# A change to a kernel

A Trainium2 kernel in raw Bass. Each change is traced through the code before it is run; then its result is given, and at the end why.

## The inputs

From the reference program:

~~~python
kernel_name = 'mk_gnn_preln_d4_gnn_r16_819a9d'
~~~

The reference program's inputs, by name, type and shape:

~~~text
x: float32 [6250, 96]
src: int32 [100000]
dst: int32 [100000]
edge_attr_32: float32 [100000, 32]
edge_type_8: int32 [100000]
L0_gnn_We: float32 [32, 96]
L0_gnn_be: float32 [96]
L0_gnn_W1: float32 [96, 96]
L0_gnn_b1: float32 [96]
L0_gnn_W2: float32 [96, 96]
L0_gnn_b2: float32 [96]
L0_gnn_gamma: float32 [96]
L0_gnn_beta: float32 [96]
L1_gnn_t_emb: float32 [1, 384]
L1_gnn_W1: float32 [96, 96]
L1_gnn_b1: float32 [96]
L1_gnn_W2: float32 [96, 96]
L1_gnn_b2: float32 [96]
L1_gnn_We: float32 [384, 96]
L1_gnn_be: float32 [96]
L2_gnn_weights: float32 [2, 8, 8, 12, 12]
L2_gnn_loop_w: float32 [2, 96, 96]
L2_gnn_bias: float32 [2, 96]
~~~

## The kernel

This version passes the check below. Parts that the changes do not touch are left out, as marked.

~~~python
import concourse.bass as bass
from concourse import mybir
from contextlib import ExitStack
F32, I32 = mybir.dt.float32, mybir.dt.int32
F16, BF16, F8 = mybir.dt.float16, mybir.dt.bfloat16, mybir.dt.float8e4
U8, U16 = mybir.dt.uint8, mybir.dt.uint16
ALU, ACT = mybir.AluOpType, mybir.ActivationFunctionType
X = mybir.AxisListType.X
P = 128
N, D, E = 6250, 96, 100000
NB = -(-N // P)
LAST = N - (NB - 1) * P
W = NB * D
ED = 32
RELS, BASES = 8, 8
SUB = D // BASES
# ... lines 17 to 20 left out
EC = E // P
ER = E - EC * P
ECP = EC + 1
CH = 71
NCH = EC // CH
assert NCH * CH == EC and NCH % 2 == 1
MC = 11
MCH = EC // MC
RING_S = 4
assert MCH * MC == EC and MCH % RING_S == RING_S - 1
# ... lines 31 to 37 stand in the diff
RW = 4 + D
RS = D + 1
SW = 2
BANK = 512
CB = BANK // D
# ... lines 43 to 47 left out
ZEROS = 80
WEIGHTS = 4 + 2 * (BASES + 2) + 4 + 4 + 4 + 2
SB = 7
SG = NB // SB
# ... lines 52 to 54 left out
QC = 44
QCHUNKS = -(-ECP // QC)
CHUNK = tuple(min(QC, ECP - i * QC) for i in range(QCHUNKS))
PAIR_COLS = ECP // 2
ODD = 64
KEYS = ODD + NB
WIDE_END = 4 * SG
HERE_PAIRS = 330
KEY_BUFS, SAME_BUFS = 2, 2
# ... lines 64 to 69 left out
PAIRS = 1152
PER_SLOT = 12
PAIR_RING = 12
HERE = 6
IN_FLIGHT = 3
LAG = 2
# ... lines 76 to 99 left out
        before, per = self.kept.pop()
        self.value = before + per * trips
def build(nc, x, src, dst, edge_attr_32, edge_type_8, L0_gnn_We, L0_gnn_be, L0_gnn_W1, L0_gnn_b1,
# ... lines 103 to 105 left out
    with ctx:
        ctx.enter_context(nc.allow_non_contiguous_dma("small weights, transposed on the way"))
        def sb(name, shape, dt=F32):
            return ctx.enter_context(nc.sbuf_tensor(name, shape, dt))
        def sem(name):
            return ctx.enter_context(nc.semaphore(name))
        rec_dst = nc.dram_tensor("rec_dst", (P * T, RW), I32).ap()
        rec_src = nc.dram_tensor("rec_src", (P * T, SW), I32).ap()
# ... lines 114 to 121 left out
        rec_dst_rows = rec_dst.rearrange("(p t) w -> p (t w)", p=P)
        rec_src_rows = rec_src.rearrange("(p t) w -> p (t w)", p=P)
# ... lines 124 to 127 left out
        tab = sb("own_term", [P, W])
        hT_whole = sb("h_transposed", [P, NB * P])
# ... lines 130 to 140 left out
        def halves(a, lo, n):
            return a[:, lo:lo + (n + 1) // 2].bitcast(BF16)[:, 0:n]
# ... lines 143 to 159 left out
        low, high = flat[:, 0:ECP].bitcast(I32), flat[:, ECP:2 * ECP].bitcast(I32)
        low_t, high_t = hT_whole[:, 0:ECP].bitcast(I32), hT_whole[:, ECP:2 * ECP].bitcast(I32)
        cell_counts = hT_whole[0:NB, 0:SG * ECP].rearrange("p (g c) -> p g c", g=SG)
        counts_pairs = hT_whole[:, 0:SG * ECP].rearrange("p (g q e) -> p g q e", g=SG, e=2)
        ends_here = acc[:, 0:HERE_PAIRS * WIDE_END // 2]
        ends_there = flat[:, 0:(PAIR_COLS - HERE_PAIRS) * WIDE_END // 2]
        pair_ends = [(0, HERE_PAIRS, halves(ends_here, 0, HERE_PAIRS * WIDE_END)
# ... lines 167 to 172 stand in the diff
        at_place = at_sel + 2 * QC * SG
        place_f = hT_whole[:, at_place:at_place + QC]
        place_i = hT_whole[:, at_place + QC:at_place + 2 * QC].bitcast(I32)
        place_h = hT_whole[:, at_place + 2 * QC:at_place + 3 * QC].bitcast(I32)
        at_keys = at_place + 3 * QC
        KEY_ROOM = QC // 2 * P * 3 // 2
        key_room = [h[:, 0:KEY_ROOM], hT_whole[:, at_keys:at_keys + KEY_ROOM]]
        key_pair = [halves(a, 0, QC // 2 * P)[0:KEYS, :] for a in key_room]
        key_each = [halves(a, QC // 2 * P // 2, QC * P)[0:KEYS, :].rearrange("p (q e n) -> p q e n", e=2, n=P)
                    for a in key_room]
# ... lines 183 to 189 stand in the diff
        ZW = RW * T // ZEROS
        zeros = rec_flat[:, RING_S * MC * ED:RING_S * MC * ED + ZW]
        BT = -(-PAIR_COLS // P)
        block_rows = halves(rec_flat, RING_S * MC * ED + ZW, 2 * BT * P)
        assert ZW * ZEROS == RW * T and ZW >= ECP and RING_S * MC * ED + ZW + BT * P <= SLOTS * GT * RW
        stage_flat = stage_room
        stage = stage_flat[:, 0:RING_S * MC * RW].bitcast(I32).rearrange("p (s c w) -> p s c w", s=RING_S, c=MC)
        stage_src = stage_flat[:, 0:2 * CH * SW].bitcast(I32).rearrange("p (s c w) -> p s c w", s=2, c=CH)
        stage_pos_flat = sb("staged_record_rows", [P, 2 * CH], I32)
# ... lines 199 to 245 left out
        before = sb("before", [P, P])
# ... lines 247 to 253 left out
        after = sb("after", [P, 4 * P], BF16)
# ... lines 255 to 274 left out
        we_diag = sb("We_diag", [P, 4 * D])
        w1a = sb("L0_W1", [D, D])
        w2a = sb("L0_W2", [D, D])
        w1b = sb("L1_W1", [D, D])
        w2b = sb("L1_W2", [D, D])
        cols = sb("L0_columns", [D, 4])
        rw = [sb(f"relation_W{i}", [D, RELS * D]) for i in range(2)]
        lw = [sb(f"loop_W{i}", [D, D]) for i in range(2)]
        bias2 = sb("L2_bias", [P, 2, D])
        be_row = sb("be_row", [P, D])
        b1_row = sb("L1_b1_row", [P, D])
        b2_row = sb("L1_b2_row", [P, D])
        be1_row = sb("L1_be_row", [P, D])
        t_rep = sb("t_emb_rep", [P, 3, P])
        t_col = sb("t_emb_col", [P, 3])
        we1 = sb("L1_We", [P, 3, D])
# ... lines 291 to 293 left out
        tot = sb("tot", [P, NB])
        tot_i = sb("tot_i", [P, NB], I32)
        ends = sb("ends", [P, NB])
# ... lines 297 to 316 left out
        WORDS_T = 1 + PER_SLOT // 6
        dve_words = loc_dst[0:1, 0:GROUPS * WORDS_T].bitcast(I32)
        dve_word = dve_words.rearrange("a (s w) -> a s w", w=WORDS_T)
        slot_base = loc_dst[0:1, GROUPS * WORDS_T:GROUPS * (WORDS_T + 1)].bitcast(I32)
        assert GROUPS * (WORDS_T + 1) <= T <= 1024 and PER_SLOT <= 16 and NB <= 64
# ... lines 322 to 329 stand in the diff
        tbank, pbank, part = banks[0:2], banks[2:4], banks[4:8]
        cell_sums = psum[:, :].rearrange("p (b n) -> p b n", n=BANK)
        HALF = GC // 2
        message_bank = psum[:, 6 * BANK:8 * BANK]
        message_sums = message_bank.rearrange("p (i w) -> p i w", w=P)[:, :, 0:RS]
        assert GT * P == 2 * BANK and RS <= P and CELLS + 1 < 512 and IN_FLIGHT <= 4 and 2 * PER_SLOT <= 24 and 3 * GT <= 24
# ... lines 336 to 338 left out
        HALF_CHUNK = QC // 2
# ... lines 340 to 345 left out
        weights_in = sem("weights_in")
        memset_done = sem("memset_done")
        rec_zero = sem("rec_zero")
# ... lines 349 to 374 left out
        ends_kept = sem("ends_kept")
        keys_zero = sem("keys_zero")
        ends_lo_ready = sem("ends_lo_ready")
        block_T_ready = sem("block_T_ready")
        same_ps = sem("same_ps")
        same_sb = sem("same_sb")
        places_ps = sem("places_ps")
        rows_made = sem("rows_made")
# ... lines 383 to 389 left out
        idx_in = [sem(f"idx_in{i}") for i in range(SLOTS)]
# ... lines 391 to 427 left out
        rows_free = sem("rows_free")
# ... lines 429 to 464 left out
        def by_node(s, lo=0, hi=NB):
# ... lines 466 to 474 left out
        def values_of(eng, a, lo, n, least, most):
            return nc.values_load_multi_w_load_instructions(
                a[0:1, bass.ds(lo, n)], engines=(eng.engine,), min_val=least, max_val=most,
                skip_runtime_bounds_check_because="the tables are bounded when they are made")[1]
# ... lines 479 to 483 left out
        def _(sp):
            for name, a in (("dst", dst), ("src", src), ("type", edge_type_8)):
                sp.dma_start(ints[name][:, 0:EC], a[0:EC * P].rearrange("(p c) -> p c", p=P)).then_inc(edges_in, 16)
# ... lines 487 to 492 stand in the diff
            ea_cols = edge_attr_32[0:EC * P, :].rearrange("(p c) f -> p (c f)", p=P)
            def load_ea(slot, at, read):
                if read is not None:
                    sp.wait_ge(ea_read, read)
# ... lines 497 to 523 stand in the diff
                    load_ea(slot, n * (MC * ED), RING_S * i + slot + 1)
            for slot in range(MCH % RING_S):
                n = MCH - MCH % RING_S + slot
                load_ea(slot, n * MC * ED, n - RING_S + 1)
            sp.wait_ge(ea_read, MCH - RING_S + 1)
            sp.dma_start(ea_in[0:ER, RING_S - 1, 0:ED], edge_attr_32[EC * P:E, :]).then_inc(ea_arrived[RING_S - 1], 16)
            sp.wait_ge(table_ready, 1)
            sp.dma_start(table_rows, tab[:, :]).then_inc(table_out, 16)
# ... lines 532 to 535 left out
            def load_records(G, g):
                sp.wait_ge(rec_free, G + 1)
                sp.dma_start(rec_in[:, g, :, :].rearrange("p t w -> p (t w)"),
                             rec_dst_rows[:, bass.ds(G * (GT * RW), GT * RW)]).then_inc(rec_arrived[g], 16)
# ... lines 540 to 545 left out
            for G in range(SLOTS, WORD_ROUNDS * SLOTS):
                load_records(G, G % SLOTS)
                if at < T:
                    load_words(1 if at < PHASES[1][1] else 2, at, at + WORDS)
                    at += WORDS
            with sp.Fori(0, ROUNDS - WORD_ROUNDS) as it:
# ... lines 552 to 561 stand in the diff
                    sp.wait_ge(rel_a, r + 1)
                    sp.wait_ge(rel_b, r + 1)
                    sp.dma_start(table_rel_rows[:, b, :], rel_st[r % REL]).then_inc(rel_out[r % REL], 16)
                stage_rows(first, lambda t: row_rel[:, bass.ds(t, GT)])
# ... lines 566 to 569 left out
            with sp.If(over_most == 0):
                def load_slots(n, source):
                    for c in range(SG):
# ... lines 573 to 577 left out
                        sp.dma_start(slots[c].bitcast(U8), source(c)).then_inc(counts_in[c], 16)
# ... lines 579 to 591 left out
            with sp.Else():
                for k in range(2):
                    sp.wait_ge(table_ready, 2 + k)
                    sp.dma_start(table_rows, tab[:, :]).then_inc(table_out, 16)
# ... lines 596 to 599 left out
                for name, a in (("dst", dst), ("src", src)):
                    sp.dma_start(ints[name][:, 0:EC], a[0:EC * P].rearrange("(p c) -> p c", p=P)).then_inc(edges_again, 16)
                    sp.dma_start(ints[name][0:ER, EC:ECP], a[EC * P:E].rearrange("(p c) -> p c", c=1)).then_inc(edges_again, 16)
# ... lines 603 to 605 left out
                sp.dma_start(tile_rows[:, :], rec_src_rows).then_inc(by_src_in, 16)
                sp.wait_ge(by_src_in, 16)
                with sp.Fori(0, STEPS) as k:
                    sp.wait_ge(table_ready, k + 4)
                    sp.dma_start(table_rows, tab[:, :]).then_inc(table_out, 16)
# ... lines 611 to 616 left out
        def _(pool):
            made = 0
# ... lines 619 to 625 left out
            pool.wait_ge(consts, made)
# ... lines 627 to 644 left out
            const(nc.gpsimd.iota(col_no[:, :], pattern=[[1, GC]], base=0, channel_multiplier=0,
                                 allow_small_or_imprecise_dtypes=True))
            assert made == CONSTS
# ... lines 648 to 654 stand in the diff
            at = bass.IndirectOffsetOnAxis
            def scatter_dst(slot, number):
                pool.wait_ge(staged, number)
                begin()
# ... lines 659 to 661 left out
            pool.wait_ge(rec_zero, 16 * (ZEROS + 2))
            with pool.Fori(0, MCH // RING_S) as i:
# ... lines 664 to 670 left out
            def gather(g, source, index, width=D):
                for j in range(GT):
                    pool.indirect_dma_start(out=rows[:, g, j, 0:D], out_offset=None, in_=source,
                                            in_offset=at(ap=index(g, j), axis=0)).then_inc(gathered[g], 16)
            pool.wait_ge(table_out, 16)
            with pool.Fori(0, ROUNDS) as it:
                for g in range(SLOTS):
                    pool.wait_ge(rec_arrived[g], 16 * (it + 1))
                    pool.wait_ge(rows_free, (it * SLOTS + g + 1) * GT)
# ... lines 680 to 690 stand in the diff
                gather_all(table_rel, first)
            pool.wait_ge(flag_ready, 1)
            over_most = pool.value_load(flag[0:1, 0:1], min_val=0, max_val=1)
            with pool.If(over_most == 0):
                for l in range(2):
                    gather_relations(l, (1 + l) * ROUNDS)
            with pool.Else():
                for n in range(2):
                    pool.wait_ge(table_out, 16 * (2 + n))
                    gather_all(table, (1 + n) * ROUNDS)
# ... lines 701 to 717 left out
                with pool.Fori(0, STEPS) as k:
                    pool.wait_ge(table_out, 16 * (k + 4))
                    begin()
                    gather_all(table, (k + 5) * ROUNDS)
        @block.scalar
        def _(act):
# ... lines 724 to 729 stand in the diff
            for e in range(2):
                at_e = e * BT * P
# ... lines 732 to 735 left out
            for e in range(2):
                at_e = e * BT * P
                act.dma_start(block_dram[e * PAIR_COLS:e * PAIR_COLS + whole, :].rearrange("(j c) p -> c j p", c=P),
# ... lines 739 to 745 left out
            def load_blocks(i):
                q0, n = i * (QC // 2), CHUNK[i] // 2
                for e in range(2):
                    first = e * PAIR_COLS + q0
                    act.dma_start(key_pair[i % KEY_BUFS][e * ODD:e * ODD + NB, 0:n * P],
                                  block_dram[first:first + n, :].rearrange("(a c) p -> a (c p)", a=1)
                                  .broadcast_to([NB, n * P])).then_inc(block_row_in[i % KEY_BUFS], 16)
            act.wait_ge(keys_zero, 1)
            act.wait_ge(blocks_out, 64)
            load_blocks(0)
            for g in range(SG):
# ... lines 757 to 767 stand in the diff
                    w = min(4, CHUNK[i] - 4 * j) * P
                    act.wait_ge(same_ps, n + 1)
                    nc.scalar.activation(same[n % SAME_BUFS][:, 0:w], same_bank[n % SAME_BUFS][:, 0:w], ACT.Relu,
                                         bias=minus_one[:, 0:1]).then_inc(same_sb, 1)
            def keep_edges(slot, n, scattered_before=None):
                act.wait_ge(ea_read, n + 1)
                nc.scalar.copy(eaT[:, 0:2 * P], edge_T[:, 0:2 * P])
                nc.scalar.copy(eaT[0:3 * ED, 2 * P:3 * P], edge_T[0:3 * ED, 2 * P:3 * P]).then_inc(ea_kept, 1)
                if scattered_before is not None:
                    act.wait_ge(scattered[slot], scattered_before)
                act.wait_ge(ea_out, n + 1)
                for k in range(3):
                    m = min(4, MC - 4 * k)
                    last = nc.scalar.copy(stage[:, slot, 4 * k:4 * k + m, 4:RW].bitcast(F32),
                                          edge_out[k][:, 0:m * D].rearrange("p (c f) -> p c f", f=D))
                last.then_inc(ea_used, 1)
            def put_together(slot, at_col):
                nc.scalar.copy(stage[:, slot, :, 0:1], srow[:, bass.ds(at_col, MC)].unsqueeze(2))
                nc.scalar.copy(stage[:, slot, :, 1:2], rrow[:, bass.ds(at_col, MC)].unsqueeze(2))
                nc.scalar.copy(stage[:, slot, :, 2:3].bitcast(F32), dloc[:, bass.ds(at_col, MC)].unsqueeze(2))
                nc.scalar.copy(stage[:, slot, :, 3:4].bitcast(F32), sloc[:, bass.ds(at_col, MC)].unsqueeze(2))
                nc.scalar.copy(stage_pos[:, slot, :], record_row[:, bass.ds(at_col, MC)]).then_inc(staged, 1)
            def places_found(i):
                keep_same(i)
                act.wait_ge(places_ps, i + 1)
# ... lines 793 to 805 stand in the diff
            keep_edges(3, 3)
            put_together(3, 3 * MC)
            places_found(1)
            for s in range(1, QN):
                places_found(s + 1)
                for slot in range(RING_S):
                    keep_edges(slot, RING_S * s + slot, s * (16 * MC))
                    put_together(slot, (RING_S * s + slot) * MC)
# ... lines 814 to 819 left out
            nc.scalar.copy(eaT[0:ED, 0:ER], edge_T[0:ED, 0:ER]).then_inc(ea_kept, 1)
# ... lines 821 to 835 left out
            def keep_cells(row, parity):
                ends = limits_of(act, cell_ends, row * SG, SG, 1, PAIRS + PAIR_RING)
                for g in range(SG):
# ... lines 839 to 841 left out
                    act.wait_ge(pairs_done, ends[g])
# ... lines 843 to 861 left out
            def keep_transposed(n):
                for q in range(NT):
                    act.wait_ge(hT_ps, n * NT + q + 1)
                    w = min(4, NB - 4 * q) * P
                    nc.scalar.copy(hT[:, q * BANK:q * BANK + w], tbank[q % 2][0:D, 0:w]).then_inc(hT_sb, 1)
            keep_transposed(0)
            for q in range(NT):
# ... lines 869 to 871 left out
                nc.scalar.activation(hT[:, at_q], part[q % 2][0:D, 0:w], ACT.Relu, bias=cols[:, 0:1]).then_inc(mlp_hid, 1)
                act.wait_ge(mlp_ps2, q + 1)
                nc.scalar.activation(hT[:, at_q], part[2 + q % 2][0:D, 0:w], ACT.Identity, bias=cols[:, 1:2]).then_inc(mlp_out, 1)
# ... lines 875 to 887 left out
            def transform(l):
                std_at = {PARTS[0][0] + 8: 1, PARTS[0][0] + 16: 2}
                for lo, hi in PARTS:
# ... lines 891 to 895 left out
                    for b in range(lo, hi):
# ... lines 897 to 902 left out
                        pair = part if r % 2 else pbank
                        if b < FIRST:
                            nc.scalar.copy(rel_st[r % REL][:, 4 * D:8 * D], pair[1][:, 0:4 * D]).then_inc(rel_b, 1)
                        nc.scalar.copy(rel_st[r % REL][:, 0:4 * D], pair[0][:, 0:4 * D]).then_inc(rel_a, 1)
            def silu():
                for p, (lo, hi) in enumerate(PARTS):
                    act.wait_ge(silu_in, p + 1)
                    nc.scalar.activation(acc[:, lo * D:hi * D], tab[:, lo * D:hi * D], ACT.Sigmoid).then_inc(silu_out, 1)
# ... lines 911 to 985 left out
        def _(pe):
            pe.sem_inc(rows_free, SLOTS * GT)
# ... lines 988 to 1034 left out
            pe.wait_ge(weights_in, 16 * WEIGHTS)
            def find_places(i):
                first, groups = i * (QC // 4), -(-CHUNK[i] // 4)
                pair, each = key_pair[i % KEY_BUFS], key_each[i % KEY_BUFS]
                pe.wait_ge(block_T_ready, i + 1)
                def compare(j):
                    w = min(4, CHUNK[i] - 4 * j)
                    if j >= SAME_BUFS:
                        pe.wait_ge(same_sb, first + j - SAME_BUFS + 1)
                    bank = same_bank[(first + j) % SAME_BUFS]
                    nc.tensor.matmul(bank[:, 0:w * P], ident16[:, :], after[:, 0:w * P], start=True, stop=False,
                                     skip_group_check=True)
                    for q in range(2 * j, 2 * j + w // 2):
                        last = nc.tensor.matmul(bank[:, 2 * (q - 2 * j) * P:2 * (q - 2 * j + 1) * P], pair[:, q * P:(q + 1) * P],
                                                each[:, q, :, :].rearrange("p e n -> p (e n)"), start=False, stop=True,
                                                skip_group_check=True)
                    last.then_inc(same_ps, 1)
                for j in range(SAME_BUFS):
                    compare(j)
                if i:
                    pe.wait_ge(rows_made, i)
                for j in range(groups):
                    pe.wait_ge(same_sb, first + j + 1)
                    for q in range(2 * j, 2 * j + min(4, CHUNK[i] - 4 * j) // 2):
                        lo, _, ends = pair_ends[0 if i * (QC // 2) + q < HERE_PAIRS else 1]
                        nc.tensor.matmul(place_of(2 * q, WIDE_END), pair[:, q * P:(q + 1) * P],
                                         ends[0:KEYS, i * (QC // 2) + q - lo, :, :, :].rearrange("p e h g -> p (e h g)"),
                                         start=True, stop=False, skip_group_check=True)
                        for c in (2 * q, 2 * q + 1):
                            last = nc.tensor.matmul(place_of(c, SG), same[(first + j) % SAME_BUFS][:, (c - 4 * j) * P:(c - 4 * j + 1) * P],
                                                    of_group[:, i * QC + c, :], start=False, stop=True,
                                                    skip_group_check=True)
                    if j + SAME_BUFS < groups:
                        compare(j + SAME_BUFS)
                last.then_inc(places_ps, 1)
            def edges_of(n, used):
# ... lines 1071 to 1078 stand in the diff
            pe.wait_ge(ge_ready, 1)
            for half in range(2):
                last = nc.tensor.matmul(part[half][0:1, 0:T // 2], ones[0:NB, 0:1],
                                        tile_ge[:, half * (T // 2):(half + 1) * (T // 2)], start=True, stop=True)
            last.then_inc(off_ready, 1)
            find_places(1)
            pe.wait_ge(tiles_known, 1)
            for s in range(1, QN):
                find_places(s + 1)
# ... lines 1088 to 1092 left out
            nc.tensor.transpose(edge_T[0:ED, 0:ER], ea_in[0:ER, RING_S - 1, 0:ED], ident[0:ER, 0:ER]).then_inc(ea_read, 1)
# ... lines 1094 to 1115 left out
            def targets_of(G, pairs):
                lo = 0 if pairs else ROW - 1
                v = values_of(pe, pe_words, G * ROW + lo, ROW - lo, 0, (1 << 24) - 1)
                known = "the tables are bounded when they are made"
# ... lines 1120 to 1126 left out
            def sum_messages(g, G, at):
                pe.wait_ge(sums_kept, G + 1)
# ... lines 1129 to 1132 left out
                pe.wait_ge(onehot_ready, G + 1)
                pe.wait_ge(msg_ready, G + 1)
                for j in range(GT):
                    nc.tensor.matmul(message_bank[:, bass.ds(at[j], RS)], onehot[:, g % 2, j * P:(j + 1) * P], rows[:, g, j, :],
                                     start=False, stop=True, skip_group_check=True).then_inc(rows_free, 1)
# ... lines 1138 to 1152 left out
            at_round = 0
            for rounds, _ in PHASES:
                with pe.Fori(0, rounds) as it:
                    for g in range(SLOTS):
                        G = (it + (LAG + at_round)) * SLOTS + g
# ... lines 1158 to 1211 left out
            def sum_slot(g, G):
                pe.wait_ge(onehot_ready, G + 1)
                pe.wait_ge(tile_added, G - GROUPS + 1)
                for j in range(GT):
                    nc.tensor.matmul(tile_sum(g, j), onehot[:, g % 2, j * P:(j + 1) * P], rows[:, g, j, 0:D],
                                     start=True, stop=True).then_inc(rows_free, 1)
# ... lines 1218 to 1226 left out
            def transform(l):
                for p, (lo, hi) in enumerate(PARTS):
# ... lines 1229 to 1236 left out
                    for b in range(lo, hi):
# ... lines 1238 to 1242 left out
                        pair = part if r % 2 else pbank
# ... lines 1244 to 1355 left out
        def _(dve):
# ... lines 1357 to 1364 left out
            V.memset(zeros, 0.0).then_inc(memset_done, 1)
# ... lines 1366 to 1377 left out
            V.memset(stage_flat[:, 0:2 * RELS * D], 0.0).then_inc(memset_done, 1)
# ... lines 1379 to 1447 left out
            then(V.tensor_tensor_scan(cell_end[:, :], cell_tot[:, :], zeros[0:NB, 0:SG], 0.0, ALU.add, ALU.add))
            then(V.tensor_tensor(cell_end[:, :], cell_end[:, :], cell_tot[:, :], ALU.subtract))
            dve.wait_ge(endT_ready, 1)
            then(V.tensor_copy(endT[:, :], tbank[1][0:NB, 0:1]))
            then(V.tensor_tensor(totT[:, :], endT[:, :], totT[:, :], ALU.subtract))
            then(V.tensor_scalar(totT[:, :], totT[:, :], float(P), None, ALU.mult))
            then(V.tensor_scalar(cell_end[:, :], cell_end[:, :], totT[:, 0:1], None, ALU.add))
# ... lines 1455 to 1467 stand in the diff
                dve.wait_ge(block_row_in[i % KEY_BUFS], 32 * (i // KEY_BUFS + 1))
                for e in range(2):
                    on = slice(e * ODD, e * ODD + NB)
                    last = V.tensor_scalar(each[on, 0:n, e, :], pair[on, 0:n * P].rearrange("p (q n) -> p q n", n=P),
                                           key_no[on, 0:1], None, ALU.is_equal)
                then(last)
                V.tensor_scalar(pair[:, 0:n * P], pair[:, 0:n * P], key_no[0:KEYS, 0:1], None,
                                ALU.is_equal).then_inc(block_T_ready, 1)
            def record_rows(i):
                n, c0 = CHUNK[i], i * QC
                dve.wait_ge(places_ps, i + 1)
                for half in range(2):
                    lo, hi = half * HALF_CHUNK, min(n, (half + 1) * HALF_CHUNK)
                    at_half = place_banks[half][:, 0:(hi - lo) * 2 * SG]
                    last = V.tensor_tensor(picked[:, lo:hi, :, :], at_half.rearrange("p (c h g) -> p c h g", h=2, g=SG),
                                           of_group[:, c0 + lo:c0 + hi, :].unsqueeze(2).broadcast_to([P, hi - lo, 2, SG]), ALU.mult)
                then(last)
                then(V.tensor_reduce(place_f[:, 0:n], picked[:, 0:n, :, :].rearrange("p c h g -> p c (h g)"), X, ALU.add))
                then(V.tensor_scalar(place_i[:, 0:n], place_f[:, 0:n], -1.0, -1.0, ALU.mult, ALU.add))
                then(V.tensor_scalar(place_h[:, 0:n], place_i[:, 0:n], 7, None, ALU.logical_shift_right))
# ... lines 1488 to 1498 stand in the diff
                then(V.memset(tiles_dst[:, :].bitcast(F32), 0.0))
                then(V.tensor_scalar(tiles_dst[:, :], tiles_dst[:, :], float(NB), None, ALU.add))
                for half in range(2):
                    lo = PADT + half * (T // 2)
                    then(V.tensor_scalar(tiles_dst[0:1, lo:lo + T // 2], part[half][0:1, 0:T // 2], float(NB - 1), None, ALU.min))
# ... lines 1504 to 1544 left out
            dve.wait_ge(weights_in, 16 * WEIGHTS)
# ... lines 1546 to 1548 left out
            V.tensor_tensor(blocks(tab), blocks(h), by_feature(be_row[:, :], NB), ALU.add).then_inc(table_ready, 1)
# ... lines 1550 to 1575 left out
            for i in range(3):
                of = slice(i * TAKE, (i + 1) * TAKE)
                then(V.tensor_scalar(cell_lim[:, :], cell_pairs[:, :], -float(i * TAKE), None, ALU.add))
                V.tensor_tensor(cell_ge, tile_no[:, 0:TAKE].unsqueeze(1).broadcast_to([NB, SG, TAKE]),
                                cell_lim[:, :].unsqueeze(2).broadcast_to([NB, SG, TAKE]), ALU.is_ge).then_inc(cell_ge_ready, 1)
# ... lines 1581 to 1615 left out
            paired = slice(LAG * SLOTS, GROUPS)
# ... lines 1617 to 1624 left out
            then(V.memset(psum[:, 0:6 * BANK], 0.0))
            then(V.memset(acc_and_n[:, :], 0.0))
            dve.sem_inc(sums_kept, 1)
            dve.sem_inc(pairs_known, 1)
            def make_onehot(g, G, places_of):
                dve.wait_ge(rows_free, (G + SLOTS - 1) * GT)
# ... lines 1631 to 1644 stand in the diff
                dve.wait_ge(rows_free, G * GT + (GT + SLOTS * GT))
# ... lines 1646 to 1656 stand in the diff
                    i = k % PAIR_RING
                    t = nc.s_assert_within(first + ((v[1 + k // 6] >> (4 * (k % 6))) & 15), 0, T - 1,
                                           skip_runtime_bounds_check_because=known) if k else first
                    dve.wait_ge(pairs_done, lo + k + 1)
                    V.tensor_scalar(code_oh[i], col_no[:, :], group_base[:, bass.ds(lo + k, 1)], src_col[:, bass.ds(t, 1)],
                                    ALU.add, ALU.is_equal)
                    V.tensor_scalar(place_oh[i], place_no[:, :], idx_all[:, bass.ds(t, 1), 3].bitcast(F32), None,
                                    ALU.is_equal).then_inc(pair_ready, 1)
            def records_read(G):
                dve.wait_ge(onehot_ready, G + 1)
# ... lines 1667 to 1672 left out
            for g in range(SLOTS):
                G = (LAG - 1) * SLOTS + g
                add_messages(LAG - 1, g)
                records_read(G)
                if g < SLOTS - 1:
                    add_sums(G)
            at_round, lo = 0, 0
            for n, (rounds, hi) in enumerate(PHASES):
                dve.wait_ge(idx_all_in[n], 16 * (1 if n == 0 else (hi - lo) // WORDS))
                word = [idx_all[:, lo:hi, w] for w in range(4)]
                then(V.scalar_tensor_tensor(src_col[:, lo:hi], word[0], float(P), word[2].bitcast(F32), ALU.mult, ALU.add))
                then(V.scalar_tensor_tensor(src_col[:, lo:hi], word[3].bitcast(F32), -float(P * NB), src_col[:, lo:hi],
                                            ALU.mult, ALU.add))
# ... lines 1686 to 1693 stand in the diff
            dve.wait_ge(pairs_done, PAIRS + PAIR_RING)
            dve.wait_ge(cells_free, CELLS + IN_FLIGHT)
            dve.wait_ge(sums_kept, T // GT + 1)
            then(V.tensor_copy(deg["dst"][:, :], acc_and_n[:, :].rearrange("p (b w) -> p b w", w=RS)[:, :, D]))
            def sum_edges(first, places_of):
                def slot_onehot(it, g):
                    make_onehot(g, (it + first) * SLOTS + g, places_of(it * (SLOTS * GT) + g * GT))
                def add_slot(it, g):
                    A = (it + (first - ROUNDS)) * SLOTS + g
                    of = values_of(dve, tiles_dst, it * (SLOTS * GT) + (g * GT + PADT), GT, 0, NB - 1)
                    dve.wait_ge(rows_free, (it + first) * (SLOTS * GT) + (g + 1 + SLOTS) * GT)
# ... lines 1705 to 1730 left out
            for q in range(NT):
                w = min(P * 4, N - q * BANK)
                dve.wait_ge(mlp_out, q + 1)
                V.bn_stats(bstats[:, q, :], hT[:, q * BANK:q * BANK + w]).then_inc(dve_step, 1)
# ... lines 1735 to 1742 left out
            V.tensor_tensor(bcol[:, 2:3], cols[:, 3:4], bcol[:, 3:4], ALU.subtract).then_inc(bn_in, 1)
# ... lines 1744 to 1764 left out
            def projected(n, to, scale, row, each=0):
                for q in range(NQ):
# ... lines 1767 to 1769 left out
                    if scale is not None:
                        V.tensor_tensor(blocks(to, q), p, by_node(scale, CB * q, CB * q + m), ALU.mult).then_inc(proj_used, 1)
                    else:
                        V.tensor_tensor(blocks(to, q), p, by_feature(row, m), ALU.add).then_inc(proj_used, 1)
# ... lines 1774 to 1815 left out
            with dve.If(over_most == 0):
                def split(c):
# ... lines 1818 to 1820 left out
                    V.tensor_tensor(zc[:, :, D:2 * D], a, zc[:, :, 0:D], ALU.subtract).then_inc(z_ready, 1)
# ... lines 1822 to 1922 left out
            with dve.Else():
# ... lines 1924 to 1928 left out
                for n, row in ((0, b1_row), (1, b2_row)):
# ... lines 1930 to 1934 left out
                    to = tab if n else acc
# ... lines 1936 to 2003 left out
~~~

## The check

Each version is built for the chip and then run in the instruction-level simulator with its race detector on. The run must end, and the outputs must be finite and agree with the reference within bounds. A version can fail by a data race, a semaphore race, a deadlock, NaN or inf, wrong values, a read of memory that it has not written, or a refusal by the build. The simulator fills memory that was never written with NaN and refuses most reads of bytes that still belong to an earlier tile.

## Change 1, to the kernel above

~~~diff
--- before.py
+++ after.py
@@ -31,7 +31,7 @@
 GT = 8
 SLOTS = 4
 T = 832
-assert T >= E // P + NB and T % (GT * SLOTS) == 0
+assert T >= E // P + NB and T % (2 * GT * SLOTS) == 0
 ROUNDS = T // (GT * SLOTS)
 PADT = GT
 GROUPS = T // GT
@@ -167,6 +167,7 @@
                       .rearrange("p (q e h g) -> p q e h g", e=2, h=2, g=SG)),
                      (HERE_PAIRS, PAIR_COLS, halves(ends_there, 0, (PAIR_COLS - HERE_PAIRS) * WIDE_END)
                       .rearrange("p (q e h g) -> p q e h g", e=2, h=2, g=SG))]
+        pieces = [(0, QC // 2, 0), (QC // 2, HERE_PAIRS, 0), (HERE_PAIRS, PAIR_COLS, 1)]
         same = [halves(hT_whole, i * BANK // 2, BANK) for i in range(SAME_BUFS)]
         at_sel = SAME_BUFS * BANK // 2
         picked = hT_whole[:, at_sel:at_sel + 2 * QC * SG].rearrange("p (c h g) -> p c h g", h=2, g=SG)
@@ -183,7 +184,7 @@
         assert SG * ECP <= NB * P and at_keys + KEY_ROOM <= NB * P and KEY_ROOM <= W and len(key_room) == KEY_BUFS
         onehot = sb("onehot", [P, 2, GT * P])
         degree_rows = onehot[0:TURNS, 0, 0:BANK]
-        idx_st = sb("staged_rows", [P, SLOTS, GT], I32)
+        idx_st = sb("staged_rows", [P, 2, SLOTS, GT], I32)
         rec_in = sb("records_in", [P, SLOTS, GT, RW], I32)
         rec_flat = rec_in[:, :, :, :].rearrange("p s t w -> p (s t w)").bitcast(F32)
         ea_in = rec_flat[:, 0:RING_S * MC * ED].rearrange("p (s w) -> p s w", s=RING_S)
@@ -322,8 +323,7 @@
         minus_one = sb("minus_one", [P, 1])
         most = sb("most", [P, 1])
         flag = sb("flag", [1, 1], I32)
-        f1 = sb("L3_factor", [P, NB])
-        f2 = sb("L3_last_factor", [P, NB])
+        f1, f2 = tot, ends
         psum = ctx.enter_context(nc.psum_tensor("bank", [P, 8 * BANK], F32))
         banks = [psum[:, i * BANK:(i + 1) * BANK] for i in range(8)]
         wide = banks[0:4]
@@ -487,6 +487,11 @@
             sp.wait_ge(edges_set, 1)
             for name, a in (("dst", dst), ("src", src), ("type", edge_type_8)):
                 sp.dma_start(ints[name][0:ER, EC:ECP], a[EC * P:E].rearrange("(p c) -> p c", c=1)).then_inc(edges_in, 16)
+            sp.wait_ge(memset_done, 1)
+            for k in range(ZEROS):
+                sp.dma_start(rec_dst_rows[:, k * ZW:(k + 1) * ZW], zeros.bitcast(I32)).then_inc(rec_zero, 16)
+            for k in range(2):
+                sp.dma_start(rec_src_rows[:, k * T:(k + 1) * T], zeros[:, 0:T].bitcast(I32)).then_inc(rec_zero, 16)
             sp.wait_ge(memset_done, 2)
             sp.dma_start(blocks(xs)[:, 0:NB - 1, :], x[0:(NB - 1) * P, :].rearrange("(b p) f -> p b f", p=P)).then_inc(x_in, 16)
             sp.dma_start(blocks(xs)[0:LAST, NB - 1, :], x[(NB - 1) * P:N, :]).then_inc(x_in, 16)
@@ -497,27 +502,6 @@
                 sp.dma_start(ea_in[:, slot, :], ea_cols[:, bass.ds(at, MC * ED)]).then_inc(ea_arrived[slot], 16)
             for n in range(RING_S):
                 load_ea(n, n * MC * ED, None)
-            for j in range(4):
-                sp.dma_start(we_diag[j * ED:(j + 1) * ED, j * D:(j + 1) * D], L0_gnn_We).then_inc(weights_in, 16)
-            for l in range(2):
-                for b in range(BASES):
-                    to = rw[l][b * SUB:(b + 1) * SUB, :].rearrange("i (r c) -> i r c", r=RELS)[:, :, b * SUB:(b + 1) * SUB]
-                    sp.dma_start(to, L2_gnn_weights[l, :, b, :, :].rearrange("r i o -> i r o")).then_inc(weights_in, 16)
-                sp.dma_start(lw[l][:, :], L2_gnn_loop_w[l, :, :]).then_inc(weights_in, 16)
-                sp.dma_start(bias2[:, l, :], L2_gnn_bias[l:l + 1, :].broadcast_to([P, D])).then_inc(weights_in, 16)
-            for to, a in ((w1a, L0_gnn_W1), (w2a, L0_gnn_W2), (w1b, L1_gnn_W1), (w2b, L1_gnn_W2)):
-                sp.dma_start(to[:, :], a).then_inc(weights_in, 16)
-            for j, a in enumerate((L0_gnn_b1, L0_gnn_b2, L0_gnn_gamma, L0_gnn_beta)):
-                sp.dma_start(cols[:, j:j + 1], a.rearrange("(p c) -> p c", c=1)).then_inc(weights_in, 16)
-            for to, a in ((be_row, L0_gnn_be), (b1_row, L1_gnn_b1), (b2_row, L1_gnn_b2), (be1_row, L1_gnn_be)):
-                sp.dma_start(to[:, :], a.rearrange("(a f) -> a f", a=1).broadcast_to([P, D])).then_inc(weights_in, 16)
-            sp.dma_start(we1[:, :, :], L1_gnn_We.rearrange("(c p) f -> p c f", p=P)).then_inc(weights_in, 16)
-            sp.dma_start(t_col[:, :], L1_gnn_t_emb.rearrange("a (c p) -> p (a c)", p=P)).then_inc(weights_in, 16)
-            sp.wait_ge(memset_done, 2)
-            for k in range(ZEROS):
-                sp.dma_start(rec_dst_rows[:, k * ZW:(k + 1) * ZW], zeros.bitcast(I32)).then_inc(rec_zero, 16)
-            for k in range(2):
-                sp.dma_start(rec_src_rows[:, k * T:(k + 1) * T], zeros[:, 0:T].bitcast(I32)).then_inc(rec_zero, 16)
             with sp.Fori(0, MCH // RING_S - 1) as i:
                 for slot in range(RING_S):
                     n = RING_S * (i + 1) + slot
@@ -552,10 +536,17 @@
                 for g in range(SLOTS):
                     load_records((it + WORD_ROUNDS) * SLOTS + g, g)
             def stage_rows(first, source):
-                with sp.Fori(0, ROUNDS) as it:
+                def stage_round(it, half, earlier):
                     for g in range(SLOTS):
-                        sp.wait_ge(rows_free, ((first + it) * SLOTS + g + 1) * GT)
-                        sp.dma_start(idx_st[:, g, :], source(it * (SLOTS * GT) + g * GT)).then_inc(idx_in[g], 16)
+                        sp.wait_ge(rows_free, ((first + it) * SLOTS + g + 1 - SLOTS) * GT)
+                        if earlier:
+                            sp.wait_ge(idx_in[g], (first - ROUNDS + it) * 16)
+                        sp.dma_start(idx_st[:, half, g, :], source(it * (SLOTS * GT) + g * GT)).then_inc(idx_in[g], 16)
+                stage_round(0, 0, False)
+                stage_round(1, 1, True)
+                with sp.Fori(0, ROUNDS // 2 - 1) as pair:
+                    for half in range(2):
+                        stage_round(2 * pair + 2 + half, half, True)
             def relation_rows(l, first):
                 for b in range(NB):
                     r = l * NB + b
@@ -648,7 +639,7 @@
             nc.gpsimd.memset(key_room[0], 0.0)
             nc.gpsimd.memset(ends_here, 0.0)
             nc.gpsimd.memset(ends_there, 0.0).then_inc(keys_zero, 1)
-            pool.wait_ge(ends_lo_ready, 2 * len(pair_ends))
+            pool.wait_ge(ends_lo_ready, 2 * len(pieces))
             nc.gpsimd.memset(key_room[1], 0.0).then_inc(keys_zero, 1)
             def begin():
                 pool.sem_inc(begun, 1)
@@ -680,11 +671,14 @@
                     begin()
                     gather(g, table, lambda g, j: rec_in[:, g, j, 0:1])
             def gather_all(source, first):
-                with pool.Fori(0, ROUNDS) as it:
-                    for g in range(SLOTS):
-                        pool.wait_ge(idx_in[g], (first - ROUNDS + it + 1) * 16)
-                        begin()
-                        gather(g, source, lambda g, j: idx_st[:, g, j:j + 1])
+                with pool.Fori(0, ROUNDS // 2) as pair:
+                    for half in range(2):
+                        it = 2 * pair + half
+                        for g in range(SLOTS):
+                            pool.wait_ge(idx_in[g], (first - ROUNDS + it + 1) * 16)
+                            pool.wait_ge(rows_free, ((first + it) * SLOTS + g + 1) * GT)
+                            begin()
+                            gather(g, source, lambda g, j: idx_st[:, half, g, j:j + 1])
             def gather_relations(l, first):
                 for j in range(REL):
                     pool.wait_ge(rel_out[j], 16 * (((l + 1) * NB + REL - 1 - j) // REL))
@@ -724,6 +718,23 @@
             def std(number, lo=0, hi=NB):
                 act.wait_ge(std_in, number)
                 nc.scalar.sqrt(rstd[:, lo:hi], rstd[:, lo:hi]).then_inc(std_out, 1)
+            act.wait_ge(memset_done, 2)
+            for j in range(4):
+                act.dma_start(we_diag[j * ED:(j + 1) * ED, j * D:(j + 1) * D], L0_gnn_We).then_inc(weights_in, 16)
+            for l in range(2):
+                for b in range(BASES):
+                    to = rw[l][b * SUB:(b + 1) * SUB, :].rearrange("i (r c) -> i r c", r=RELS)[:, :, b * SUB:(b + 1) * SUB]
+                    act.dma_start(to, L2_gnn_weights[l, :, b, :, :].rearrange("r i o -> i r o")).then_inc(weights_in, 16)
+                act.dma_start(lw[l][:, :], L2_gnn_loop_w[l, :, :]).then_inc(weights_in, 16)
+                act.dma_start(bias2[:, l, :], L2_gnn_bias[l:l + 1, :].broadcast_to([P, D])).then_inc(weights_in, 16)
+            for to, a in ((w1a, L0_gnn_W1), (w2a, L0_gnn_W2), (w1b, L1_gnn_W1), (w2b, L1_gnn_W2)):
+                act.dma_start(to[:, :], a).then_inc(weights_in, 16)
+            for j, a in enumerate((L0_gnn_b1, L0_gnn_b2, L0_gnn_gamma, L0_gnn_beta)):
+                act.dma_start(cols[:, j:j + 1], a.rearrange("(p c) -> p c", c=1)).then_inc(weights_in, 16)
+            for to, a in ((be_row, L0_gnn_be), (b1_row, L1_gnn_b1), (b2_row, L1_gnn_b2), (be1_row, L1_gnn_be)):
+                act.dma_start(to[:, :], a.rearrange("(a f) -> a f", a=1).broadcast_to([P, D])).then_inc(weights_in, 16)
+            act.dma_start(we1[:, :, :], L1_gnn_We.rearrange("(c p) f -> p c f", p=P)).then_inc(weights_in, 16)
+            act.dma_start(t_col[:, :], L1_gnn_t_emb.rearrange("a (c p) -> p (a c)", p=P)).then_inc(weights_in, 16)
             act.wait_ge(blocks_ps, 1)
             whole = PAIR_COLS // P * P
             left = PAIR_COLS - whole
@@ -757,11 +768,15 @@
                 act.wait_ge(ends_ready, g + 1)
                 nc.scalar.copy(counts_pairs[ODD:KEYS, g, :, :], counts_pairs[0:NB, g, :, :]).then_inc(ends_kept, 1)
             act.wait_ge(ends_kept, SG)
-            for lo, hi, pe_ in pair_ends:
+            def high_ends(piece):
+                lo, hi, n = piece
+                q0, _, ends = pair_ends[n]
                 for e in range(2):
                     on = slice(e * ODD, e * ODD + NB)
-                    nc.scalar.activation(pe_[on, :, e, 0, :], counts_pairs[on, :, lo:hi, e].rearrange("p g q -> p q g"),
+                    nc.scalar.activation(ends[on, lo - q0:hi - q0, e, 0, :],
+                                         counts_pairs[on, :, lo:hi, e].rearrange("p g q -> p q g"),
                                          ACT.Identity, scale=-1.0).then_inc(ends_kept, 1)
+            high_ends(pieces[0])
             def keep_same(i):
                 for j in range(-(-CHUNK[i] // 4)):
                     n = i * (QC // 4) + j
@@ -793,13 +808,17 @@
                 if i + KEY_BUFS < QCHUNKS:
                     load_blocks(i + KEY_BUFS)
                 act.wait_ge(rows_made, i + 1)
-            act.wait_ge(memset_done, 2)
             keep_edges(0, 0)
-            keep_edges(1, 1)
+            keep_same(0)
+            high_ends(pieces[1])
+            high_ends(pieces[2])
+            act.wait_ge(rows_made, 1)
+            put_together(0, 0)
+            act.wait_ge(places_ps, 1)
+            load_blocks(2)
             act.wait_ge(keys_zero, 2)
             load_blocks(1)
-            places_found(0)
-            put_together(0, 0)
+            keep_edges(1, 1)
             put_together(1, MC)
             keep_edges(2, 2)
             put_together(2, 2 * MC)
@@ -1071,8 +1090,8 @@
                 edge_product(n % RING_S, n, (n // RING_S + 1) * 16)
                 edge_product_end(n, used)
             edges_of(0, None)
+            find_places(0)
             edges_of(1, 1)
-            find_places(0)
             edges_of(2, 2)
             edges_of(3, 3)
             pe.wait_ge(ea_used, 4)
@@ -1455,13 +1474,17 @@
             for g in range(SG):
                 V.tensor_tensor_scan(cell_counts[:, g, :], cell_counts[:, g, :], zeros[0:NB, 0:ECP],
                                      cell_end[:, g:g + 1], ALU.add, ALU.add).then_inc(ends_ready, 1)
-            for n, (lo, hi, ends_) in enumerate(pair_ends):
+            def low_ends(i):
+                lo, hi, n = pieces[i]
+                q0, _, ends = pair_ends[n]
                 for e in range(2):
                     on = slice(e * ODD, e * ODD + NB)
-                    dve.wait_ge(ends_kept, SG + 2 * n + e + 1)
-                    V.scalar_tensor_tensor(ends_[on, :, e, 1, :], counts_pairs[on, :, lo:hi, e].rearrange("p g q -> p q g"),
-                                           -1.0, ends_[on, :, e, 0, :], ALU.mult, ALU.subtract).then_inc(ends_lo_ready, 1)
-            dve.wait_ge(ends_lo_ready, 2 * len(pair_ends))
+                    dve.wait_ge(ends_kept, SG + 2 * i + e + 1)
+                    V.scalar_tensor_tensor(ends[on, lo - q0:hi - q0, e, 1, :],
+                                           counts_pairs[on, :, lo:hi, e].rearrange("p g q -> p q g"),
+                                           -1.0, ends[on, lo - q0:hi - q0, e, 0, :], ALU.mult,
+                                           ALU.subtract).then_inc(ends_lo_ready, 1)
+                dve.wait_ge(ends_lo_ready, 2 * (i + 1))
             def block_columns(i):
                 n = CHUNK[i] // 2
                 pair, each = key_pair[i % KEY_BUFS], key_each[i % KEY_BUFS]
@@ -1488,11 +1511,14 @@
                 then(V.tensor_scalar(place_i[:, 0:n], place_i[:, 0:n], P - 1, None, ALU.bitwise_and))
                 V.scalar_tensor_tensor(record_row[:, c0:c0 + n], place_i[:, 0:n], float(T), place_h[:, 0:n], ALU.mult,
                                        ALU.add).then_inc(rows_made, 1)
+            low_ends(0)
             block_columns(0)
             then(V.tensor_scalar(tile_ge[:, :], tile_no[:, :], endT[:, 0:1], None, ALU.is_ge))
             dve.sem_inc(ge_ready, 1)
+            record_rows(0)
+            low_ends(1)
+            low_ends(2)
             block_columns(1)
-            record_rows(0)
             block_columns(2)
             def block_of_tiles(number):
                 dve.wait_ge(off_ready, number)
@@ -1631,14 +1657,16 @@
                 V.tensor_tensor(onehot[:, g % 2, :].rearrange("p (t n) -> p t n", t=GT),
                                 places[:, :].rearrange("p (t n) -> p t n", t=GT),
                                 places_of.unsqueeze(2).broadcast_to([P, GT, P]), ALU.is_equal).then_inc(onehot_ready, 1)
-            def add_messages(it, g):
+            def add_messages(it, g, paired=False):
                 dve.wait_ge(rec_arrived[g], it * 16 + 16)
                 make_onehot(g, it * SLOTS + g, rec_in[:, g, :, 2].bitcast(F32))
+                numbers = numbers_of(it * SLOTS + g) if paired else None
                 dve.wait_ge(gathered[g], it * (16 * GT) + 16 * GT)
                 m = rows[:, g, :, 0:D]
                 V.tensor_tensor(m, m, rec_in[:, g, :, 4:RW].bitcast(F32), ALU.add).then_inc(pre_ready, 1)
                 dve.wait_ge(pre_ready, it * SLOTS + g + 1)
                 V.tensor_scalar(m, m, 0.0, None, ALU.max).then_inc(msg_ready, 1)
+                return numbers
             def add_sums(G, b=None):
                 if b is None:
                     b = values_of(dve, slot_base, G, 1, 0, NB - GT)[0]
@@ -1646,11 +1674,14 @@
                 dve.wait_ge(sums_kept, G + 1)
                 a = acc_and_n[:, bass.ds(b * RS, GT * RS)].rearrange("p (i w) -> p i w", w=RS)
                 V.tensor_tensor(a, a, message_sums, ALU.add).then_inc(sums_kept, 1)
-            def pair_onehots(lo, G):
-                known = "the tables are bounded when they are made"
+            known = "the tables are bounded when they are made"
+            def numbers_of(G):
                 v = values_of(dve, dve_words, G * WORDS_T, WORDS_T, 0, (1 << 24) - 1)
                 first = nc.s_assert_within(v[0] & 1023, 0, T - 1, skip_runtime_bounds_check_because=known)
                 b = nc.s_assert_within(v[0] >> 10, 0, NB - GT, skip_runtime_bounds_check_because=known)
+                return v, first, b
+            def pair_onehots(lo, G, numbers):
+                v, first, b = numbers
                 for k in range(PER_SLOT):
                     if k == HALF_SLOT:
                         add_sums(G - 1, b)
@@ -1686,8 +1717,8 @@
                 with dve.Fori(0, rounds) as it:
                     for g in range(SLOTS):
                         G = (it + (LAG + at_round)) * SLOTS + g
-                        add_messages(it + (LAG + at_round), g)
-                        pair_onehots((it + at_round) * (SLOTS * PER_SLOT) + g * (PER_SLOT), G)
+                        numbers = add_messages(it + (LAG + at_round), g, paired=True)
+                        pair_onehots((it + at_round) * (SLOTS * PER_SLOT) + g * (PER_SLOT), G, numbers)
                         records_read(G)
                 at_round, lo = at_round + rounds, hi
             add_sums(GROUPS - 1)
~~~

### Trace

1. Hunks in order.
 - `assert T % (2 * GT * SLOTS) == 0`; T is 832.
 - `pieces`: three ranges of pair columns for the tables of ends.
 - `idx_st` gains a dimension of 2.
 - `f1, f2 = tot, ends` replaces two buffers.
 - SP: the zero writes to `rec_dst` and `rec_src` move up behind `memset_done` 1; the weight loads leave SP.
 - `stage_rows`: two halves, waits on `rows_free` and `idx_in`.
 - Pool: `ends_lo_ready` threshold becomes `2 * len(pieces)`; `gather_all` takes the halves and waits on `rows_free`.
 - ACT: weight loads at its start; `high_ends(piece)`; new order of `keep_edges`, `keep_same`, `high_ends`, `put_together`, `load_blocks`.
 - PE: `find_places(0)` moves before `edges_of(1, 1)`.
 - DVE: `low_ends(i)`; `record_rows(0)` now runs before `low_ends(1)` and `low_ends(2)`; `numbers_of` is split from `pair_onehots`.

2. Sizes. 832 / 64 = 13, so the assertion holds; ROUNDS = 832 / 32 = 26 and `ROUNDS // 2` = 13. EC = 781, ECP = 782, PAIR_COLS = 391, QC = 44. The pieces are (0, 22), (22, 330) and (330, 391), covering every pair column once. `idx_st` grows by 4 * 8 * 4 = 128 bytes per partition, and two [P, 49] fp32 buffers leave, 392 bytes. Space shrinks.

3. `f1, f2 = tot, ends`. Is either still live when the factors are made? The readers and writers of `tot`, `ends`, `f1` and `f2` are in left-out lines, so this stays open. The local name `ends` inside `high_ends`, `low_ends` and `find_places` is bound in those functions and does not disturb the outer one.

4. Zero writes. The printed first increment of `memset_done` is `V.memset(zeros, 0.0).then_inc(memset_done, 1)`, so value 1 covers the source. `zeros` lies at `rec_flat` columns 1408 to 2448, beyond `ea_in` at 0 to 1408. `pool.wait_ge(rec_zero, 16 * (ZEROS + 2))` still collects 82 transfers. Closed.

5. Weights. ACT waits `memset_done` 2 as SP did, then issues 4 + 20 + 4 + 4 + 4 + 2 = 38 loads, equal to WEIGHTS, on one semaphore that PE and DVE await in full. The ACT queue is HWDGE, and these are uncast copies. The later `act.wait_ge(memset_done, 2)` that was removed is subsumed by the one at the start.

6. `stage_rows`. `rows_free` starts at 32 and gains 8 per consumed group. For group G the new wait is (G - 3) * 8, so groups up to G - 8 have been consumed; that group was the last user of the same half and slot. Trip 0 of `first = 26`: G = 104, wait 101 * 8 = 808, no prior `idx_st` use. Round 1 uses half 1 and waits `idx_in[g]` 16. Rounds 2 and 3 come at pair 0; round 25 comes at pair 11 with half 1, and `range` 12 * 2 + 2 = 26 rounds. Pool awaits `idx_in[g]` at 16 * (it + 1) and then `rows_free` at (G + 1) * 8, the old condition for reusing the rows.
 Can two transfers on one `idx_in[g]` be in flight when layer 1 begins with `earlier` False? SP first waits `rel_a` and `rel_b` for layer 1's blocks. Their transform should follow layer 0's sums, though those lines are left out. Nothing printed shows a fault.

7. Deadlock check of the new order. DVE: `low_ends(0)` needs `ends_kept` 7 + 2, from `high_ends(pieces[0])`. `block_columns(0)` gives `block_T_ready` 1. PE runs `edges_of(0)`, then `find_places(0)`. ACT runs `keep_edges(0, 0)`, then `keep_same(0)`, matching PE. DVE's `record_rows(0)` awaits `places_ps` 1, then `low_ends(1)` awaits `ends_kept` 10 and 11, which ACT supplies without waiting for `rows_made`. `keys_zero` 2 follows `ends_lo_ready` 6. `load_blocks(2)` refills `key_room[0]` after `places_ps` 1. No cycle.

8. What do the moved reads find? `high_ends(pieces[1])` reads `counts_pairs[on, :, lo:hi, e]`, and `counts_pairs = hT_whole[:, 0:SG * ECP]`, columns 0 to 5474, where pair q of group g with parity e lies at 782 * g + 2 * q + e. Piece 1 has q from 22 to 329: group 0 occupies columns 44 to 659, group 1 columns 826 to 1441.
 The scratch of place finding shares `hT_whole`. `same` is `halves(hT_whole, i * BANK // 2, BANK)`: columns 0 to 256 and 256 to 512. `at_sel` = 512, so `picked` is 512 to 1128. `place_f`, `place_i` and `place_h` end at 1260. All of it lies inside the counts.

9. ACT order: `keep_same(0)` writes `same[n % SAME_BUFS][:, 0:w]` over columns 0 to 512 on all partitions. Only then do `high_ends(pieces[1])` and `high_ends(pieces[2])` run. Group 0's counts for q from 22 to 255 are already replaced by bf16 equality flags. Was there a copy of the counts elsewhere? `ends_here` and `ends_there` hold only piece 0 at this point, since `high_ends(pieces[0])` filled q below 22. So piece 1's group 0 is wrong on every schedule.

10. Across engines. DVE's `record_rows(0)` awaits only `dve.wait_ge(places_ps, i + 1)`, then writes `picked[:, lo:hi, :, :]` over 512 to 1128 and `place_f`, `place_i`, `place_h` over 1128 to 1260. ACT's read of piece 1 covers 512 to 659 and 826 to 1260 among others, on partitions 0 to 48 and 64 to 112. Is there a wait between the two?
 `places_ps` 1 depends on PE, which depends on `same_sb` from `keep_same(0)`, the ACT instructions before `high_ends(pieces[1])`. It says nothing of that later ACT read. DVE's first `ends_kept` wait after this, in `low_ends(1)`, comes after `record_rows(0)`. In the other direction, ACT's `act.wait_ge(rows_made, 1)` stands behind both `high_ends` calls. Nothing orders the ACT reads with the DVE writes. The Trainium skill's architecture page states that engines run in parallel and synchronise only through semaphores.

11. In the old order, all of `pair_ends` passed through ACT and DVE with `dve.wait_ge(ends_lo_ready, 2 * len(pair_ends))` before `block_columns(0)`. That protected the scratch, and it is gone except for piece 0. The second key buffer keeps its protection: Pool's memset of `key_room[1]` awaits `ends_lo_ready` 6.

12. DVE messages. `numbers_of` loads the words before the `gathered` wait and hands the values on; tables and group index G are unchanged. Closed.

13. Ranking. The unordered pair of step 10 occurs during the first chunk, before any output exists. The overwritten counts of step 9 would yield finite wrong record rows, visible only later through misplaced records. With the race detector on, the forecast is that a data race on `hT_whole`, between DVE's `picked` writes and ACT's `counts_pairs` reads, is reported first; wrong values are the runner-up.

Verdict before the run: it fails with a data race (chance of passing: 3 in 100).

### Result

The version failed with a data race.

~~~text
RaceCondition: Single-core race (core 0)
READ(h_transposed) without proper synchronization with prior op WRITE(h_transposed) which is Activation instruction #96, but this READ is only synchronized with Activation instructions through #94.
Prior Instruction I-5462 : ACT Activation wait:S[same_ps]>=11 out=[dt.bfloat16@h_transposed_set:[[12544, 128], [1, 512]]] in=[dt.float32@bank_set:[[4096, 128], [1, 512]], dt.float32@minus_one_set:[[1, 128], [1, 1]], 1, 0] func=ActivationFunctionType.Relu  update:S[same_sb]++1
Current Instruction I-5463 : ACT Activation out=[dt.bfloat16@edge_sums_set+616:[[9506, 49], [28, 308], [1, 7]]] in=[dt.float32@h_transposed_set+44:[[6272, 49], [2, 308], [782, 7]], 0, -1, 0] func=ActivationFunctionType.Identity  update:S[ends_kept]++1
~~~

## Trying a fix

Step 9 found it: Activation #96, the `keep_same(0)` Relu at `same_ps` 11, writes `h_transposed` before I-5463 reads 308 pairs from +44. Step 10's `picked` writes share the slip. The repair must finish every counts read before either scratch write; no printed spare columns need claiming.

~~~diff
--- before.py
+++ after.py
@@ -810,7 +810,8 @@
                 act.wait_ge(rows_made, i + 1)
             keep_edges(0, 0)
-            keep_same(0)
             high_ends(pieces[1])
             high_ends(pieces[2])
+            act.wait_ge(ends_lo_ready, 2 * len(pieces))
+            keep_same(0)
             act.wait_ge(rows_made, 1)
             put_together(0, 0)
@@ -1516,7 +1517,7 @@
             then(V.tensor_scalar(tile_ge[:, :], tile_no[:, :], endT[:, 0:1], None, ALU.is_ge))
             dve.sem_inc(ge_ready, 1)
-            record_rows(0)
             low_ends(1)
             low_ends(2)
+            record_rows(0)
             block_columns(1)
             block_columns(2)
~~~

`ends_lo_ready` 6 follows all six DVE reads, each behind its ACT read, so `keep_same(0)` overwrites only spent counts. `record_rows(0)` follows them too. No cycle appears: `high_ends` needs nothing from place finding, and `block_T_ready` 1 precedes `low_ends(1)`. No space is added. The remaining risk is a hidden fault in the `f1`, `f2` aliases, whose users are left out, or in the staging halves. Chance of passing: 82 in 100.

The patched version passed the check.

The printed waits and order now put the counts reads of all three pieces before the scratch writes, and the run reports no race; it tests neither hunk alone, and the patched version was not run on a chip. The wait and the order cure the fault and give up the overlap of ACT's `high_ends` for pieces 1 and 2 with chunk 0's `record_rows`. `block_columns(0)` and PE's first two compares still need not wait for pieces 1 and 2. "The repair must finish every counts read" is too strong: scratch in a free buffer would also do.

## Why change 1 failed

The rule is from the Trainium skill's page on VectorE: its DRAIN does not make a same-engine read after a write safe, and the two ACT instructions here need a wait or an explicit drain between them even on one engine. A wait alone would not do here, since the data must also outlive the write. Formerly `dve.wait_ge(ends_lo_ready, 2 * len(pair_ends))` before `block_columns(0)` protected the counts.

The chip's results would be wrong too: the last flag write waits for `compare(10)`, which waits `same_sb` 9, so the writes of n = 0 to 8 into both `same` buffers are complete before piece 1 is read, and the counts are lost.

The trace in hindsight. Steps 8 and 9 decided it. Step 9 had exactly the reported pair but filed it as wrong values only.

Step 13 is false: "between DVE's `picked` writes and ACT's `counts_pairs` reads, is reported first"; the message names two ACT instructions. Its claim that step 9's overwrite is "visible only later" is false too, since that overwrite is what was reported.

The race of step 10 follows from the printed waits but was not run as far as a report; in the patched version `record_rows(0)` comes after `low_ends(2)`, so it is absent. The doubts of steps 3 and 6 rested on left-out lines; the patched version keeps the change's lines there and passes the simulator.

To carry over. When reads of a buffer are moved behind work whose scratch overlays it, list every scratch write that can now land before those reads, same-engine ones included. A write over data still needed must be ordered behind the reads or moved to other memory; a semaphore from the write to the read would only quiet the race detector.
